# A change to a kernel

A Trainium2 kernel in raw Bass. Each change is traced through the code before it is run; then its result is given, and at the end why.

## The inputs

From the reference program:

~~~python
kernel_name = 'mk_seq_postln_d1_jaxref_r4_5a2d15'
_drawn_inputs = setup_inputs
def setup_inputs(seed: int=0):
    np.random.seed(seed)
    _w = jnp.asarray
    def _L0_attn_setup():
        import jax, jax.numpy as jnp
        import numpy as np
        DIM = 256
        HEADS = 16
        HEAD_DIM = DIM // HEADS
        B, N = (2, 512)
        SCALE = 1.0 / np.float32(np.sqrt(DIM))
        def _split_heads(t):
            b, n, _ = t.shape
            return jnp.moveaxis(t.reshape(b, n, HEADS, HEAD_DIM), 2, 0)
        key = jax.random.key(seed)
        ks = jax.random.split(key, 9)
        s = 0.02
        return {'x': jax.random.normal(ks[0], (B, N, DIM), dtype=jnp.float32), 'Wq': jax.random.normal(ks[1], (DIM, DIM), dtype=jnp.float32) * s, 'bq': jax.random.normal(ks[2], (DIM,), dtype=jnp.float32) * s, 'Wk': jax.random.normal(ks[3], (DIM, DIM), dtype=jnp.float32) * s, 'bk': jax.random.normal(ks[4], (DIM,), dtype=jnp.float32) * s, 'Wv': jax.random.normal(ks[5], (DIM, DIM), dtype=jnp.float32) * s, 'bv': jax.random.normal(ks[6], (DIM,), dtype=jnp.float32) * s, 'Wo': jax.random.normal(ks[7], (DIM, DIM), dtype=jnp.float32) * s, 'bo': jax.random.normal(ks[8], (DIM,), dtype=jnp.float32) * s}
    _L0_attn_in = _L0_attn_setup()
    def _L0_ffn_setup():
        import jax, jax.numpy as jnp
        import numpy as np
        DIM = 256
        HIDDEN = 768
        SCALE = 1.0 / 127.0
        def _dequant(w_int, dtype):
            return w_int.astype(dtype) * jnp.asarray(SCALE, dtype)
        key = jax.random.key(seed)
        k_x, k_g, k_u, k_d = jax.random.split(key, 4)
        x = jax.random.normal(k_x, (4, 512, DIM), dtype=jnp.float32)
        w_gate = jax.random.randint(k_g, (HIDDEN, DIM), -127, 128, dtype=jnp.int32)
        w_up = jax.random.randint(k_u, (HIDDEN, DIM), -127, 128, dtype=jnp.int32)
        w_down = jax.random.randint(k_d, (DIM, HIDDEN), -127, 128, dtype=jnp.int32)
        return {'x': x, 'w_gate': w_gate, 'w_up': w_up, 'w_down': w_down}
    _L0_ffn_in = _L0_ffn_setup()
    _d = {'L0_attn_x': _L0_attn_in['x'], 'L0_attn_Wq': _L0_attn_in['Wq'], 'L0_attn_bq': _L0_attn_in['bq'], 'L0_attn_Wk': _L0_attn_in['Wk'], 'L0_attn_bk': _L0_attn_in['bk'], 'L0_attn_Wv': _L0_attn_in['Wv'], 'L0_attn_bv': _L0_attn_in['bv'], 'L0_attn_Wo': _L0_attn_in['Wo'], 'L0_attn_bo': _L0_attn_in['bo'], 'L0_ffn_w_gate': _L0_ffn_in['w_gate'], 'L0_ffn_w_up': _L0_ffn_in['w_up'], 'L0_ffn_w_down': _L0_ffn_in['w_down']}
    _x0 = _d['L0_attn_x']
    _d['L0_attn_x'] = jax.random.normal(jax.random.fold_in(jax.random.key(seed), 1), (16, 1024, 256), dtype=_x0.dtype)
    del _x0
    return _d
def setup_inputs(seed=0):
    import zlib
    import numpy as np
    out = dict(_drawn_inputs(seed))
    spreads = {}
    factors = {'L0_attn_Wq': 8.0,
     'L0_attn_bq': 8.0,
     'L0_attn_Wk': 8.0,
     'L0_attn_bk': 8.0,
     'L0_attn_Wv': 8.0,
     'L0_attn_bv': 6.011,
     'L0_attn_Wo': 5.493}
    for name, (base, spread) in spreads.items():
        noise = np.random.default_rng([zlib.crc32(name.encode()), seed]).standard_normal(out[name].shape)
        drawn = base * np.exp(spread * noise) if base else spread * noise
        out[name] = jnp.asarray(drawn.astype(out[name].dtype))
    for name, factor in factors.items():
        out[name] = (out[name] * factor).astype(out[name].dtype)
    return out
~~~

## The kernel

This version passes the check below. Parts that the changes do not touch are left out, as marked.

~~~python
from contextlib import ExitStack
import concourse.bass as bass
from concourse import mybir
F32 = mybir.dt.float32
F16 = mybir.dt.float16
BF16 = mybir.dt.bfloat16
I32 = mybir.dt.int32
ALU = mybir.AluOpType
ACT = mybir.ActivationFunctionType
AX_X = mybir.AxisListType.X
RMAX = bass.bass_isa.ReduceOp.max
P = 128
BATCHES = 16
TOKENS = 1024
DIM = 256
HIDDEN = 768
HEADS = 16
HEAD_DIM = DIM // HEADS
TILES = TOKENS // P
CHUNKS = DIM // P
HCHUNKS = HIDDEN // P
HALF = 512
HALVES = TOKENS // HALF
TPH = TILES // HALVES
GROUP = 4
GROUPS = HEADS // GROUP
# ... lines 27 to 39 left out
ROWS = len(Q_PARTS) * HEAD_DIM
SHIFT_ROWS = 3
# ... lines 42 to 53 stand in the diff
POST = len(POST_FILLS)
AT = {what: f for f, what in enumerate(POST_FILLS)}
# ... lines 56 to 58 left out
def build(nc, x, Wq, bq, Wk, bk, Wv, bv, Wo, bo, w_gate, w_up, w_down, out):
    ctx = ExitStack()
    with ctx:
        def sb(name, shape, dt=F32):
            return ctx.enter_context(nc.sbuf_tensor(name, shape, dt))
        def sem(name):
            return ctx.enter_context(nc.semaphore(name))
# ... lines 66 to 70 left out
        x_res = sb("x_res", [P, TILES, DIM])
        xT = sb("xT", [P, CHUNKS, TOKENS])
        parts = sb("parts", [P, 2, 3, TOKENS], BF16)
        rest = sb("rest", [P, 2, HALF])
        squares = sb("squares", [P, 4, TOKENS], BF16)
        inv = sb("inv", [P, HALVES, HALF])
        inv_swapped = sb("inv_swapped", [P, HALVES, HALF])
        outT = sb("outT", [P, GROUPS, TOKENS])
        h32 = sb("h32", [P, 2, HALF])
        WqT = sb("WqT", [P, CHUNKS, DIM])
        WkT = sb("WkT", [P, CHUNKS, DIM])
        WvT = sb("WvT", [P, CHUNKS, DIM])
        WoT = sb("WoT", [P, GROUPS, DIM])
        gateT = sb("gateT", [P, 3, CHUNKS * HIDDEN], BF16)
# ... lines 85 to 91 stand in the diff
        norms = sb("norms", [P, QK])
        norm2 = sb("norm2", [P, 2])
# ... lines 94 to 127 left out
        down_raw = flat[:, 5120:6656].rearrange("p (c n) -> p c n", c=CHUNKS)
        wo_plain = flat[:, 6656:7168]
        w_rest = [flat[:, 7168:7680], flat[:, 7680:8192]]
        psum = ctx.enter_context(nc.psum_tensor("psum", [P, 8, HALF], F32))
        bank = [psum[:, i, :] for i in range(8)]
# ... lines 133 to 138 stand in the diff
        consts_ready = sem("consts_ready")
# ... lines 140 to 146 stand in the diff
        norm2_ready, norm2_reduced, flag_ready = sem("norm2_ready"), sem("norm2_reduced"), sem("flag_ready")
        gen_fill, gen_free = sem("gen_fill"), sem("gen_free")
        shift_ready, shift_loaded = sem("shift_ready"), sem("shift_loaded")
        scores_ready, probs_ready, pv_done = sem("scores_ready"), sem("probs_ready"), sem("pv_done")
        inv_ready, swapped_ready, acc_free = sem("inv_ready"), sem("swapped_ready"), sem("acc_free")
        post_fill, post_free = sem("post_fill"), sem("post_free")
        x1_hi_ready, tanh_ready, h_hi_ready, h_lo_ready = sem("x1_hi_ready"), sem("tanh_ready"), sem("h_hi_ready"), sem("h_lo_ready")
        stats_ready, rstd_ready, x1_ready, y_ready = sem("stats_ready"), sem("rstd_ready"), sem("x1_ready"), sem("y_ready")
        out_stored = sem("out_stored")
# ... lines 156 to 159 left out
        def _(sp):
            for n, w in enumerate((Wq, Wk, Wv, Wo)):
                sp.dma_start(w4_raw[:, n, :, :], w.rearrange("(c p) k -> p c k", p=P)).then_inc(weights_loaded, 16)
# ... lines 163 to 172 stand in the diff
            for head in range(HEADS):
                c, r = head // CHEADS, (head % CHEADS) * HEAD_DIM
                g, to = head // GROUP, (head % GROUP) * VW + (head % 2) * HEAD_DIM
                sp.dma_start(WoT[to:to + HEAD_DIM, g, :], wo_plain[r:r + HEAD_DIM, c * DIM:(c + 1) * DIM]
                             ).then_inc(wo_placed, 16)
            def store_parts(b, idx):
                sp.wait_ge(lo_ready, QK * b + 2 * idx + 2)
                sp.wait_ge(squares_ready, QK * b + 2 * idx + 2)
                sp.dma_start(parts_dram[b, idx].rearrange("j p n -> p j n"), parts[:, idx % 2, :, :]
                             ).then_inc(parts_stored[idx % 2], 16)
            def load_stack(b, g):
                slot, c, at = g % 2, g // 2, (g % 2) * GROUP
# ... lines 185 to 190 left out
            def load_shift(b, g):
                sp.wait_ge(shift_ready, GROUPS * b + g + 1)
                for r in range(SHIFT_ROWS):
                    sp.dma_start(kstack[ROWS + r:ROWS + r + 1, g % 2, :, :].rearrange("o h (t n) -> o (h t) n", t=TILES),
                                 shift_parts[:, r, :]).then_inc(shift_loaded, 16)
            for idx in range(4):
                store_parts(0, idx)
            for s in range(2):
                sp.wait_ge(parts_stored[s], 32)
            load_stack(0, 0)
            load_shift(0, 0)
# ... lines 202 to 211 stand in the diff
                sp.dma_start(x_res[:, :, :], x_v[b]).then_inc(x_res_loaded, 16)
                load_shift(b, 1)
                if not last:
                    store_parts(b + 1, 0)
                sp.wait_ge(scores_ready, UNITS * b + GROUP * TILES)
                load_stack(b, 2)
                if not last:
# ... lines 219 to 222 left out
                sp.wait_ge(scores_ready, UNITS * b + 2 * GROUP * TILES)
# ... lines 224 to 227 left out
                if not last:
                    sp.wait_ge(scores_ready, UNITS * b + 3 * GROUP * TILES)
                    for s in range(2):
                        sp.wait_ge(parts_stored[s], 32 * (b + 2))
                    load_stack(b + 1, 0)
                    load_shift(b + 1, 0)
                    sp.wait_ge(scores_ready, UNITS * (b + 1))
                    load_stack(b + 1, 1)
                for s in range(2):
                    sp.wait_ge(y_ready, 4 * b + 2 * (s + 1))
# ... lines 238 to 243 left out
            sp.wait_ge(out_stored, 32 * BATCHES)
        @block.gpsimd
        def _(pool):
            step = 0
            def then(ins):
                nonlocal step
                step += 1
                ins.then_inc(pool_step, 1)
                pool.wait_ge(pool_step, step)
            then(nc.gpsimd.memset(ident[:, :], 0.0))
            nc.gpsimd.affine_select(out=ident[:, :], in_=ident[:, :], compare_op=ALU.not_equal, fill=1.0, base=0,
                                    pattern=[[-1, P]], channel_multiplier=1).then_inc(consts_ready, 1)
# ... lines 256 to 259 left out
            nc.gpsimd.affine_select(out=blk, in_=blk, compare_op=ALU.is_ge, fill=0.0, base=HEAD_DIM - 1,
                                    pattern=[[HEAD_DIM, CHEADS], [0, HEAD_DIM]], channel_multiplier=-1
                                    ).then_inc(consts_ready, 1)
            nc.gpsimd.memset(v[:, :, :, HEAD_DIM:2 * HEAD_DIM], 1.0).then_inc(consts_ready, 1)
            nc.gpsimd.memset(WoT[:, :, :], 0.0).then_inc(wo_zeroed, 1)
            then(nc.gpsimd.memset(minus_half[:, :], -0.5))
            then(nc.gpsimd.memset(eps[:, :], EPS))
            then(nc.gpsimd.memset(margin[:, :], NORM_MARGIN))
# ... lines 268 to 282 stand in the diff
                nc.gpsimd.tensor_tensor(norm2_safe[:, :], norm2[:, :], margin[:, :], ALU.mult)
                pool.drain()
                nc.gpsimd.partition_all_reduce(norm2_all[:, :], norm2_safe[:, :], P, RMAX).then_inc(norm2_reduced, 1)
            def make_rstd(b, j, which):
                tiles = slice(2 * j, 2 * j + 2)
                n = TILES * b + 4 * which + j
                pool.wait_ge(stats_ready, n + 1)
                nc.gpsimd.tensor_tensor(vareps[:, tiles], meanvar[:, tiles, 1], eps[:, tiles], ALU.add
                                        ).then_inc(pool_step, 1)
                pool.wait_ge(pool_step, n + 1 + setup_steps)
                nc.gpsimd.tensor_tensor(rstd[:, tiles], vareps[:, tiles], minus_half[:, tiles], ALU.pow
                                        ).then_inc(rstd_ready, 1)
            def batch(b, last):
                pool.wait_ge(x_res_loaded, 16 * (b + 1))
                nc.gpsimd.tensor_tensor(x_res[:, :, :], x_res[:, :, :],
# ... lines 298 to 304 stand in the diff
                    hf, hc = g // HCHUNKS, g % HCHUNKS
                    pool.wait_ge(h_hi_ready, 2 * HCHUNKS * b + g + 1)
                    nc.gpsimd.tensor_tensor(hT[hf][1][:, hc, :], h32[:, g % 2, :], hT[hf][0][:, hc, :], ALU.subtract
# ... lines 308 to 315 stand in the diff
            batch(BATCHES - 1, True)
# ... lines 317 to 334 stand in the diff
                for u in range(UNITS):
                    k, h = u // GROUP, u % GROUP
                    act.wait_ge(scores_ready, UNITS * b + u + 1)
                    if h == 0 and k >= 2:
                        act.wait_ge(pv_done, 2 * STEPS * b + 2 * (k - 1))
                    nc.scalar.activation(probs[:, k % 2, h, :], scores[u % 2].rearrange("p a n -> p (a n)"), ACT.Exp,
# ... lines 341 to 350 stand in the diff
                    act.wait_ge(post_fill, POST * b + f + 1)
                    nc.scalar.activation(x1T[0][:, c, hf * HALF:(hf + 1) * HALF], bank[f % 4], ACT.Copy
                                         ).then_inc(x1_hi_ready, 1)
                def tanh(g):
                    f = AT["gate", g]
                    act.wait_ge(post_fill, POST * b + f + 1)
# ... lines 357 to 366 left out
                for g in range(2 * HCHUNKS):
# ... lines 368 to 370 left out
                    if g == 1:
                        for n in range(2, 4):
# ... lines 373 to 380 stand in the diff
            batch(0, True, False)
            with act.Fori(1, BATCHES - 1) as b:
# ... lines 383 to 385 left out
        def _(dve):
            steps = 0
            def then(ins):
                nonlocal steps
                steps += 1
                ins.then_inc(dve_step, 1)
                dve.wait_ge(dve_step, steps)
            nc.vector.memset(qstack[ROWS:ROWS + SHIFT_ROWS, :, :, :], 1.0).then_inc(consts_ready, 1)
            then(nc.vector.memset(rowmax[:, :], 0.0))
            for f, t in enumerate((wo_plain, WqT, WkT, WvT)):
                dve.wait_ge(setup_fill, f + 1)
                o = t if f == 0 else t[:, :, :].rearrange("p c n -> p (c n)")
                nc.vector.tensor_copy(o, bank[f % 4]).then_inc(setup_free, 1)
# ... lines 399 to 403 left out
            for t in (gateT, upT, downT):
                for i in range(3):
# ... lines 406 to 408 left out
                    ins = nc.vector.tensor_tensor(w_rest[0], bank[f % 4], t[:, 0, cols], ALU.subtract)
                    ins.then_inc(setup_free, 1)
# ... lines 411 to 416 left out
            then(nc.vector.tensor_scalar(wtmp[:, 0:1], wmax[:, 0:1], wmax[:, 1:2], None, ALU.mult))
            then(nc.vector.reciprocal(wtmp[:, 1:2], wtmp[:, 0:1]))
            then(nc.vector.tensor_scalar(h_scale[:, :], wtmp[:, 1:2], H_SCALE, None, ALU.mult))
            then(nc.vector.tensor_scalar(down_scale[:, :], wtmp[:, 0:1], 0.5 * W_SCALE ** 3 / H_SCALE, None, ALU.mult))
# ... lines 421 to 434 stand in the diff
                        dve.wait_ge(lo_ready, QK * b + j - 1)
# ... lines 436 to 459 stand in the diff
                                        ALU.is_ge).then_inc(flag_ready, 1)
            general = dve.alloc_register("dve_general")
            def prepare_shift(n, first=False):
                with dve.If_eq(general, 1):
                    dve.sem_inc(gen_free, 2)
                    with dve.Fori(0, GROUP) as h:
                        for w in range(TILES * HALVES):
                            dve.wait_ge(gen_fill, GEN_FILL * n + TILES * HALVES * h + w + 1)
                            nc.vector.tensor_reduce(halfmax[:, bass.ds(TILES * HALVES * h + w, 1)], bank[RING + w % 2],
                                                    AX_X, ALU.max).then_inc(gen_free, 1)
                    dve.drain()
                    nc.vector.tensor_reduce(rowmax[:, 0:GROUP * TILES],
                                            halfmax[:, :].rearrange("p (n f) -> p n f", f=HALVES), AX_X, ALU.max
                                            ).then_inc(gen_free, 1)
                    R = GROUP * TILES
                    dve.wait_ge(gen_fill, GEN_FILL * (n + 1))
                    nc.vector.tensor_scalar(shift[0:R, 0, :], bank[RING][0:R, 0:P], -1.0, None, ALU.mult)
                    dve.drain()
                    if not first:
                        dve.wait_ge(shift_loaded, 16 * SHIFT_ROWS * n)
                    nc.vector.tensor_copy(shift_parts[:, 0, :], shift[0:R, 0, :])
                    dve.drain()
                    nc.vector.tensor_tensor(shift[0:R, 1, :], shift[0:R, 0, :], shift_parts[:, 0, :], ALU.subtract)
                    dve.drain()
                    nc.vector.tensor_copy(shift_parts[:, 1, :], shift[0:R, 1, :])
                    dve.drain()
                    nc.vector.tensor_tensor(shift_parts[:, 2, :], shift[0:R, 1, :], shift_parts[:, 1, :],
                                            ALU.subtract).then_inc(shift_ready, 1)
                with dve.Else():
                    dve.sem_inc(gen_free, GEN_FREE)
                    if not first:
                        dve.wait_ge(shift_loaded, 16 * SHIFT_ROWS * n)
                    nc.vector.memset(shift_parts[:, :, :], 0.0).then_inc(shift_ready, 1)
            swap = [(i + HEAD_DIM) % VW for i in range(VW)]
            def take_group(b, g):
                for hf in range(HALVES):
                    n = 2 * GROUPS * b + 2 * g + hf + 1
                    dve.wait_ge(pv_done, 2 * STEPS * b + 2 * (TILES * (g + 1) - 1) + hf + 1)
                    nc.vector.reciprocal(inv[:, hf, :], bank[ACC + hf]).then_inc(inv_ready, 1)
                    dve.drain()
                    nc.vector.stream_shuffle(inv_swapped[:, hf, :], inv[:, hf, :], swap).then_inc(swapped_ready, 1)
                    dve.wait_ge(swapped_ready, n)
                    nc.vector.tensor_tensor(outT[:, g, hf * HALF:(hf + 1) * HALF], bank[ACC + hf],
                                            inv_swapped[:, hf, :], ALU.mult).then_inc(acc_free, 1)
            def add_and_stats(b, what, j, scale):
                f = AT[what, j]
                tiles = x_res[:, 2 * j:2 * j + 2, :].rearrange("p t d -> p (t d)")
                dve.wait_ge(post_fill, POST * b + f + 1)
                nc.vector.scalar_tensor_tensor(out=tiles, in0=bank[f % 4], scalar=scale, in1=tiles, op0=ALU.mult,
                                               op1=ALU.add).then_inc(post_free, 1)
# ... lines 510 to 512 left out
                dve.drain()
                for i in range(2):
                    ins = nc.vector.bn_aggr(meanvar[:, 2 * j + i, :], stats[:, 2 * j + i, :])
                ins.then_inc(stats_ready, 1)
            def normalise(b, j, which, done):
                dve.wait_ge(rstd_ready, TILES * b + 4 * which + j + 1)
                for i in range(2):
                    t = 2 * j + i
                    ins = nc.vector.tensor_scalar(x_res[:, t, :], x_res[:, t, :], meanvar[:, t, 0:1],
                                                  rstd[:, t:t + 1], ALU.subtract, ALU.mult)
                ins.then_inc(done, 1)
            def post(b):
# ... lines 525 to 530 left out
                def gate(g):
                    f = AT["gate", g]
                    dve.wait_ge(tanh_ready, 2 * HCHUNKS * b + g + 1)
                    nc.vector.scalar_tensor_tensor(out=gated[g % 2], in0=tanh_out[g % 2], scalar=1.0, in1=bank[f % 4],
                                                   op0=ALU.add, op1=ALU.mult).then_inc(post_free, 1)
                    dve.wait_ge(post_fill, POST * b + f + 2)
                    dve.wait_ge(post_free, POST * b + f + 1)
                    if g >= 2:
                        dve.wait_ge(h_lo_ready, 2 * HCHUNKS * b + g - 1)
# ... lines 540 to 546 stand in the diff
                        normalise(b, j - 1, 0, x1_ready)
                normalise(b, 3, 0, x1_ready)
# ... lines 549 to 555 left out
                for j in range(4):
                    add_and_stats(b, "down", j, down_scale[:, 0:1])
                    if j >= 1:
# ... lines 559 to 564 stand in the diff
                        dve.wait_ge(flag_ready, b + 2)
                    if k % TILES == 0 and k:
                        take_group(b, k // TILES - 1)
                    if k == RELOAD and not last:
# ... lines 569 to 585 stand in the diff
            prepare_shift(0, True)
            batch(0, True, False)
            with dve.Fori(1, BATCHES - 1) as b:
                batch(b, False, False)
# ... lines 590 to 596 stand in the diff
            pe.wait_ge(consts_ready, 4)
            pe.wait_ge(weights_loaded, 16 * 4)
            tiles = []
            for n in (3, 0, 1, 2):
                tiles += [w4_raw[:, n, o, k * P:(k + 1) * P] for k in range(CHUNKS) for o in range(CHUNKS)]
            for raw in (gate_raw, up_raw):
                tiles += [raw[:, hc, k * P:(k + 1) * P] for k in range(CHUNKS) for hc in range(HCHUNKS)]
            tiles += [down_raw[:, c, hc * P:(hc + 1) * P] for hc in range(HCHUNKS) for c in range(CHUNKS)]
            fills = len(tiles) // 4
            for f in range(fills):
                if f == 4:
                    pe.wait_ge(wmax_ready, 1)
                if f >= 4:
                    pe.wait_ge(setup_free, f - 3)
# ... lines 611 to 647 stand in the diff
                slot = g % 2
                kflat = kstack[0:ROWS, slot, :, :].rearrange("r h n -> r (h n)")
                qflat = qstack[0:ROWS, slot, :, :].rearrange("r h n -> r (h n)")
                with pe.If_eq(general, 1):
                    with pe.Fori(0, GROUP) as h:
                        for w in range(TILES * HALVES):
                            t, hf = w // HALVES, w % HALVES
                            if w == 0:
                                stack_here(n, slot, b, g)
                                pe.wait_ge(work_free, work_done)
                            pe.wait_ge(gen_free, GEN_FREE * n + TILES * HALVES * h + w + 1)
                            mm(bank[RING + w % 2], kflat[:, bass.ds(TOKENS * h + P * t, P)],
                               qflat[:, bass.ds(TOKENS * h + HALF * hf, HALF)], True, True).then_inc(gen_fill, 1)
                    pe.wait_ge(gen_free, GEN_FREE * (n + 1))
                    flip(bank[RING][:, 0:P], rowmax[:, :]).then_inc(gen_fill, 1)
                    pe.wait_ge(shift_ready, n + 1)
# ... lines 664 to 672 stand in the diff
                    if t == 0 and h == 0:
                        stack_here(GROUPS * b + g, g % 2, b, g)
                        pe.wait_ge(shift_loaded, 16 * SHIFT_ROWS * (GROUPS * b + g + 1))
                    if u >= 2:
                        pe.wait_ge(probs_ready, UNITS * b + u - 1)
                    for hf in range(HALVES):
                        ins = mm(scores[u % 2][:, hf, :], qstack[:, g % 2, h, t * P:(t + 1) * P],
                                 kstack[:, g % 2, h, hf * HALF:(hf + 1) * HALF], True, True)
                    ins.then_inc(scores_ready, 1)
                def products(k, hf):
                    g, t = k // TILES, k % TILES
                    if hf == 0:
                        pe.wait_ge(probs_ready, UNITS * b + GROUP * (k + 1))
                    if t == 0 and (g >= 1 or not first):
                        pe.wait_ge(acc_free, 2 * GROUPS * b + 2 * (g - 1) + hf + 1)
                    for h in range(GROUP):
                        at = (h % 2) * HEAD_DIM
# ... lines 690 to 696 stand in the diff
                    if k:
                        products(k - 1, 0)
# ... lines 699 to 702 left out
                    if k == RELOAD and not last:
                        pe.reg_load(general, flag[0:1, 0:1])
# ... lines 705 to 726 stand in the diff
                        return POST * b + f + 1
                    for what, n in POST_FILLS[AT["gate", 0]:]:
                        f = AT[what, n]
                        o = bank[f % 4]
                        pe.wait_ge(post_free, POST * b + f - 3)
                        if what == "x1T":
                            ins = flip_x1(f, n)
                        elif what in ("gate", "up"):
# ... lines 735 to 739 left out
                            for m, (k, i, part) in enumerate(terms):
                                at = k * HIDDEN + hc * P
                                ins = mm(o, w[:, part, at:at + P], x1T[i][:, k, hf * HALF:(hf + 1) * HALF],
                                         m == 0, m == len(terms) - 1)
                        else:
                            hf = n // 2
                            pe.wait_ge(h_lo_ready, 2 * HCHUNKS * b + HCHUNKS * (hf + 1))
                            for s in range(2):
# ... lines 748 to 750 left out
                                for m, (hc, i, part) in enumerate(terms):
                                    ins = mm(o[:, s * DIM:(s + 1) * DIM], hT[hf][i][:, hc, t * P:(t + 1) * P],
                                             downT[:, part, hc * DIM:(hc + 1) * DIM], m == 0, m == len(terms) - 1)
                        ins.then_inc(post_fill, 1)
                def flip_x1(f, n):
                    hf, c = n // 2, n % 2
                    pe.wait_ge(x1_ready, 4 * b + 2 * hf + 2)
# ... lines 758 to 773 stand in the diff
                    flip_x1(f, n).then_inc(post_fill, 1)
                with pe.If_eq(wide_weights, 1):
# ... lines 776 to 788 stand in the diff
                attention(b, first, last)
                post(b, last)
# ... lines 791 to 811 left out
~~~

## The check

Each version is built for the chip and then run in the instruction-level simulator with its race detector on. The run must end, and the outputs must be finite and agree with the reference within bounds. A version can fail by a data race, a semaphore race, a deadlock, NaN or inf, wrong values, a read of memory that it has not written, or a refusal by the build. The simulator fills memory that was never written with NaN and refuses most reads of bytes that still belong to an earlier tile. The race detector takes semaphore waits and drains, with what follows from them, as order. Queue order serves between TensorE's matmuls and transposes, except in the row-tile case below; on another engine it does not order a compute instruction's write after an earlier compute instruction's read, whatever the distance. It also counts as data races, when nothing orders them, two engines on one PSUM bank and 32-partition quadrant, reads included; two matmuls from different row tiles of one tiling mode into one bank and quadrant; and two Pool instructions in which different Q7 cores both read or both write the same 16 partitions, the cores being counted from each operand's start partition. A wait on an engine's compute instruction covers its earlier compute instructions. Most reads of SBUF or PSUM bytes last written under another tensor's name are refused, padding included.

## Change 1, to the kernel above

~~~diff
--- before.py
+++ after.py
@@ -42,12 +42,23 @@
 UNITS = HEADS * TILES
 STEPS = GROUPS * TILES
 PREPARE = 4
-T0, QK0, N0, V0, WORK = 0, 4, 12, 20, 24
-QK = N0 - QK0
-STEP_OF = {**{T0 + i: 2 + i for i in range(4)}, **{QK0 + i: 6 + i for i in range(8)},
-           **{N0 + i: 15 + i for i in range(8)}}
+QK = 8
+NEXT_ITEMS = ([(-1, "xT", 0), (-1, "xT", 1), (0, "xT", 2), (0, "xT", 3)] + [(2 + j, "qk", j) for j in range(QK)]
+              + [(16 + j // 2, "norm", j) for j in range(QK)] + [(STEPS, "v", j) for j in range(4)])
+OUT_ITEMS = [(TILES * (g + 1) + 3 + j, "out", 4 * g + j) for g in range(GROUPS - 1) for j in range(4)]
+FIRST = [item[1:] for item in NEXT_ITEMS]
+ITEMS = sorted(NEXT_ITEMS + OUT_ITEMS, key=lambda item: item[0])
+LAST_ITEMS = OUT_ITEMS
 DECIDE = 24
 RELOAD = 28
+def base(b):
+    return len(FIRST) + len(ITEMS) * b
+def freed(b):
+    return len(FIRST) - 4 + (len(ITEMS) - 4) * b
+def place(items, kind, n):
+    return [item[-2:] for item in items].index((kind, n))
+def before(items, step):
+    return sum(item[0] < step for item in items)
 POST_FILLS = ([("out", j) for j in range(4)] + [("x1T", 0), ("x1T", 1)]
               + [(w, g) for g in range(2) for w in ("gate", "up")] + [("x1T", 2), ("x1T", 3)]
               + [(w, g) for g in range(2, 2 * HCHUNKS) for w in ("gate", "up")] + [("down", j) for j in range(4)])
@@ -85,7 +96,7 @@
         upT = sb("upT", [P, 3, CHUNKS * HIDDEN], BF16)
         downT = sb("downT", [P, 3, HCHUNKS * DIM], BF16)
         bqk = sb("bqk", [P, 4])
-        bv_all = sb("bv_all", [P, DIM])
+        bv_col = sb("bv_col", [P, CHUNKS])
         bo_all = sb("bo_all", [P, DIM])
         ident = sb("ident", [P, P])
         blocks = sb("blocks", [P, P], BF16)
@@ -133,6 +144,7 @@
         scores = [psum[:, 2 * s:2 * s + 2, :] for s in range(2)]
         ACC, RING = 4, 6
         parts_dram = nc.dram_tensor("parts_dram", (BATCHES, 4, 3, P, TOKENS), BF16, kind="Internal").ap()
+        bv_spread, wo_bv_made, bo_ready = sem("bv_spread"), sem("wo_bv_made"), sem("bo_ready")
         weights_loaded, ints_loaded, biases_loaded = sem("weights_loaded"), sem("ints_loaded"), sem("biases_loaded")
         wmax_ready, wmax_reduced, wide_ready = sem("wmax_ready"), sem("wmax_reduced"), sem("wide_ready")
         wo_zeroed, wo_placed = sem("wo_zeroed"), sem("wo_placed")
@@ -140,7 +152,7 @@
         pool_step, dve_step = sem("pool_step"), sem("dve_step")
         setup_fill, setup_free = sem("setup_fill"), sem("setup_free")
         x_pre_loaded, x_res_loaded, x_res_biased = sem("x_pre_loaded"), sem("x_res_loaded"), sem("x_res_biased")
-        work_fill, work_free = sem("work_fill"), sem("work_free")
+        work_fill, work_free, v_free = sem("work_fill"), sem("work_free"), sem("v_free")
         hi_ready, mid_ready, lo_ready, squares_ready = sem("hi_ready"), sem("mid_ready"), sem("lo_ready"), sem("squares_ready")
         parts_stored = [sem("parts_stored0"), sem("parts_stored1")]
         stack_loaded = [sem("stack_loaded0"), sem("stack_loaded1")]
@@ -163,10 +175,10 @@
             for dst, w in ((gate_raw, w_gate), (up_raw, w_up), (down_raw, w_down)):
                 sp.dma_start(dst.bitcast(I32), w.rearrange("(c p) k -> p c k", p=P)).then_inc(ints_loaded, 16)
             sp.dma_start(x_pre[:, :, :], x_v[0]).then_inc(x_pre_loaded, 16)
-            with nc.allow_non_contiguous_dma(reason="two bias vectors, once"):
+            with nc.allow_non_contiguous_dma(reason="three bias vectors, once"):
                 sp.dma_start(bqk[:, 0:2], bq.rearrange("(c p) -> p c", p=P)).then_inc(biases_loaded, 16)
+                sp.dma_start(bv_col[:, :], bv.rearrange("(c p) -> p c", p=P)).then_inc(biases_loaded, 16)
                 sp.dma_start(bqk[:, 2:4], bk.rearrange("(c p) -> p c", p=P)).then_inc(biases_loaded, 16)
-            sp.dma_start(bv_all[:, :], bv.partition_broadcast(P)).then_inc(biases_loaded, 16)
             sp.dma_start(bo_all[:, :], bo.partition_broadcast(P)).then_inc(biases_loaded, 16)
             sp.wait_ge(setup_free, 4)
             sp.wait_ge(wo_zeroed, 1)
@@ -202,10 +214,10 @@
             load_stack(0, 1)
             def batch(b, first, last):
                 if not last:
-                    if not first:
-                        sp.wait_ge(work_fill, WORK * b + QK0)
+                    if first:
+                        sp.wait_ge(work_fill, place(FIRST, "xT", 3) + 1)
                     else:
-                        sp.wait_ge(work_fill, QK0)
+                        sp.wait_ge(work_fill, base(b - 1) + place(ITEMS, "xT", 3) + 1)
                     sp.dma_start(x_pre[:, :, :], x_v[b + 1]).then_inc(x_pre_loaded, 16)
                 if not first:
                     sp.wait_ge(out_stored, 32 * b)
@@ -268,15 +280,13 @@
             pool.wait_ge(wmax_ready, 1)
             nc.gpsimd.partition_all_reduce(wmax_all[:, :], wmax[:, :], P, RMAX).then_inc(wmax_reduced, 1)
             setup_steps = step
-            def split(b, first):
+            def split(b):
                 for j in range(QK):
                     s, idx, hf = j % 2, j // 2, j % 2
                     cols = slice(hf * HALF, (hf + 1) * HALF)
                     pool.wait_ge(mid_ready, QK * b + j + 1)
                     nc.gpsimd.tensor_tensor(parts[:, idx % 2, 2, cols], rest[:, s, :], parts[:, idx % 2, 1, cols],
                                             ALU.subtract).then_inc(lo_ready, 1)
-                    if j == 0 and not first:
-                        pool.wait_ge(work_free, WORK * (b - 1) + V0)
                     nc.gpsimd.tensor_tensor(squares[:, idx, cols], parts[:, idx % 2, 0, cols],
                                             parts[:, idx % 2, 0, cols], ALU.mult).then_inc(squares_ready, 1)
                 pool.wait_ge(norm2_ready, b + 1)
@@ -298,7 +308,7 @@
                                         bo_all[:, :].unsqueeze(1).to_broadcast([P, TILES, DIM]), ALU.add
                                         ).then_inc(x_res_biased, 1)
                 if not last:
-                    split(b + 1, False)
+                    split(b + 1)
                 for j in range(4):
                     make_rstd(b, j, 0)
                 for g in range(2 * HCHUNKS):
@@ -308,8 +318,8 @@
                                             ).then_inc(h_lo_ready, 1)
                 for j in range(4):
                     make_rstd(b, j, 1)
-            pool.wait_ge(biases_loaded, 64)
-            split(0, True)
+            split(0)
+            pool.wait_ge(bo_ready, 1)
             batch(0, False)
             with pool.Fori(1, BATCHES - 1) as b:
                 batch(b, False)
@@ -317,18 +327,27 @@
         @block.scalar
         def _(act):
             act.wait_ge(biases_loaded, 64)
-            def hi(b, j, first):
-                idx, hf, f = j // 2, j % 2, QK0 + j
-                act.wait_ge(work_fill, WORK * b + f + 1)
+            def hi(b, j, start, at, first):
+                idx, hf = j // 2, j % 2
+                act.wait_ge(work_fill, start + at + 1)
                 if hf == 0 and not (first and idx < 2):
                     act.wait_ge(parts_stored[idx % 2], 32 * b + 16 * (idx // 2))
-                nc.scalar.activation(parts[:, idx % 2, 0, hf * HALF:(hf + 1) * HALF], bank[RING + f % 2],
+                nc.scalar.activation(parts[:, idx % 2, 0, hf * HALF:(hf + 1) * HALF], bank[RING + at % 2],
                                      ACT.Identity, bias=bqk[:, idx:idx + 1]).then_inc(hi_ready, 1)
-            def mid(b, j):
+            def mid(j, n):
                 idx, hf = j // 2, j % 2
-                act.wait_ge(work_free, WORK * b + QK0 + j + 1)
+                act.wait_ge(work_free, n + 1)
                 nc.scalar.activation(parts[:, idx % 2, 1, hf * HALF:(hf + 1) * HALF], rest[:, j % 2, :],
                                      ACT.Copy).then_inc(mid_ready, 1)
+            def copy_v(j, start, at):
+                act.wait_ge(work_fill, start + at + 1)
+                for i in range(2):
+                    vt = v[:, 2 * j + i, :, :].rearrange("p r (e d) -> p r e d", e=3)
+                    ins = nc.scalar.activation(
+                        vt[:, :, 0:3:2, :],
+                        bank[RING + at % 2][:, i * DIM:(i + 1) * DIM].rearrange("p (r e d) -> p r e d", e=2, d=HEAD_DIM),
+                        ACT.Copy)
+                ins.then_inc(v_free, 1)
             def attention(b, first, last):
                 if not first:
                     act.wait_ge(post_free, POST * b)
@@ -341,10 +360,16 @@
                                          scale=SCORE_SCALE).then_inc(probs_ready, 1)
                     if last:
                         continue
-                    if h == 1 and k - 1 - STEP_OF[QK0] in range(QK):
-                        hi(b + 1, k - 1 - STEP_OF[QK0], False)
-                    if h == 3 and k - 1 - STEP_OF[QK0] in range(QK):
-                        mid(b + 1, k - 1 - STEP_OF[QK0])
+                    for n, (s, kind, j) in enumerate(ITEMS):
+                        if kind == "qk" and s == k - 1:
+                            if h == 1:
+                                hi(b + 1, j, base(b), n, False)
+                            if h == 3:
+                                mid(j, freed(b) + n)
+                if not last:
+                    act.wait_ge(pv_done, 2 * STEPS * (b + 1))
+                    for j in range(4):
+                        copy_v(j, base(b), place(ITEMS, "v", j))
             def post(b):
                 def x1_hi(n):
                     f, hf, c = AT["x1T", n], n // 2, n % 2
@@ -373,8 +398,10 @@
                             x1_hi(n)
                 h_hi(2 * HCHUNKS - 1)
             for j in range(QK):
-                hi(0, j, True)
-                mid(0, j)
+                hi(0, j, 0, place(FIRST, "qk", j), True)
+                mid(j, place(FIRST, "qk", j))
+            for j in range(4):
+                copy_v(j, 0, place(FIRST, "v", j))
             def batch(b, first, last):
                 attention(b, first, last)
                 post(b)
@@ -421,14 +448,20 @@
             then(nc.vector.tensor_reduce(wtmp[:, 2:3], wmax[:, :], AX_X, ALU.max))
             nc.vector.tensor_scalar(wide[:, :], wtmp[:, 2:3], W_EXACT, None, ALU.is_gt).then_inc(wide_ready, 1)
             dve.wait_ge(biases_loaded, 64)
-            def take_work(b, f, first):
-                o = bank[RING + f % 2]
-                if f < QK0:
-                    hf, c = (f - T0) // 2, (f - T0) % 2
-                    dve.wait_ge(work_fill, WORK * b + f + 1)
+            dve.wait_ge(consts_ready, 4)
+            for c in range(CHUNKS):
+                ins = nc.vector.tensor_scalar(rest[:, 0, c * P:(c + 1) * P], ident[:, :], 0.0, bv_col[:, c:c + 1],
+                                              ALU.mult, ALU.add)
+            ins.then_inc(bv_spread, 1)
+            dve.wait_ge(wo_bv_made, 1)
+            nc.vector.tensor_tensor(bo_all[:, :], bank[ACC][:, 0:DIM], bo_all[:, :], ALU.add).then_inc(bo_ready, 1)
+            def take_work(b, kind, j, n, bank_of, first):
+                o = bank[RING + bank_of]
+                if kind == "xT":
+                    hf, c = j // 2, j % 2
+                    dve.wait_ge(work_fill, n + 1)
                     nc.vector.tensor_copy(xT[:, c, hf * HALF:(hf + 1) * HALF], o).then_inc(work_free, 1)
-                elif f < N0:
-                    j = f - QK0
+                elif kind == "qk":
                     idx, hf = j // 2, j % 2
                     dve.wait_ge(hi_ready, QK * b + j + 1)
                     if j >= 2 or not first:
@@ -436,24 +469,20 @@
                     nc.vector.scalar_tensor_tensor(out=rest[:, j % 2, :], in0=o, scalar=bqk[:, idx:idx + 1],
                                                    in1=parts[:, idx % 2, 0, hf * HALF:(hf + 1) * HALF],
                                                    op0=ALU.add, op1=ALU.subtract).then_inc(work_free, 1)
-                elif f < V0:
-                    dve.wait_ge(work_fill, WORK * b + f + 1)
-                    nc.vector.tensor_reduce(norms[:, f - N0:f - N0 + 1], o, AX_X, ALU.max).then_inc(work_free, 1)
-                    if f == V0 - 1:
-                        dve.wait_ge(work_free, WORK * b + V0)
+                elif kind == "norm":
+                    dve.wait_ge(work_fill, n + 1)
+                    nc.vector.tensor_reduce(norms[:, j:j + 1], o, AX_X, ALU.max).then_inc(work_free, 1)
+                    if j == QK - 1:
+                        dve.drain()
                         nc.vector.tensor_reduce(norm2[:, :], norms[:, :].rearrange("p (t j) -> p t j", t=2), AX_X,
                                                 ALU.max).then_inc(norm2_ready, 1)
-                else:
-                    if first and f == V0:
-                        dve.wait_ge(consts_ready, 4)
-                    dve.wait_ge(work_fill, WORK * b + f + 1)
-                    for i in range(2):
-                        vt = v[:, 2 * (f - V0) + i, :, :].rearrange("p r (e d) -> p r e d", e=3)
-                        ins = nc.vector.tensor_tensor(
-                            vt[:, :, 0:3:2, :],
-                            o[:, i * DIM:(i + 1) * DIM].rearrange("p (r e d) -> p r e d", e=2, d=HEAD_DIM),
-                            bv_all[:, :].rearrange("p (r e d) -> p r e d", e=2, d=HEAD_DIM), ALU.add)
-                    ins.then_inc(work_free, 1)
+                elif kind == "out":
+                    if j == 0:
+                        dve.wait_ge(x_res_biased, b + 1)
+                    dve.wait_ge(work_fill, n + 1)
+                    i = 2 * (j % 4)
+                    tiles = x_res[:, i:i + 2, :].rearrange("p t d -> p (t d)")
+                    nc.vector.tensor_tensor(tiles, o, tiles, ALU.add).then_inc(work_free, 1)
             def decide(b):
                 dve.wait_ge(norm2_reduced, b + 1)
                 nc.vector.tensor_scalar(flag[:, :], norm2_all[:, 0:1], norm2_all[:, 1:2], NORM_LIMIT, ALU.mult,
@@ -540,7 +569,6 @@
                     nc.vector.scalar_tensor_tensor(out=h32[:, g % 2, :], in0=gated[g % 2], scalar=h_scale[:, 0:1],
                                                    in1=bank[(f + 1) % 4], op0=ALU.mult, op1=ALU.mult
                                                    ).then_inc(post_free, 1)
-                dve.wait_ge(x_res_biased, b + 1)
                 for j in range(4):
                     add_and_stats(b, "out", j, 1.0)
                     if j >= 1:
@@ -559,6 +587,12 @@
                         normalise(b, j - 1, 1, y_ready)
                 normalise(b, 3, 1, y_ready)
             def batch(b, first, last):
+                items = LAST_ITEMS if last else ITEMS
+                def take_items(step):
+                    for n, (s, kind, j) in enumerate(items):
+                        if s == step:
+                            take_work(b if kind == "out" else b + 1, kind, j, base(b) + n, n % 2, False)
+                take_items(-1)
                 for k in range(STEPS):
                     if k == DECIDE and not last:
                         decide(b + 1)
@@ -569,17 +603,11 @@
                         dve.reg_load(general, flag[0:1, 0:1])
                     if k % TILES == PREPARE and not (last and k // TILES == GROUPS - 1):
                         prepare_shift(GROUPS * b + k // TILES + 1)
-                    if not last:
-                        for f in range(V0):
-                            if STEP_OF[f] == k:
-                                take_work(b + 1, f, False)
+                    take_items(k)
                 take_group(b, GROUPS - 1)
-                if not last:
-                    for f in range(V0, WORK):
-                        take_work(b + 1, f, False)
                 post(b)
-            for f in range(WORK):
-                take_work(0, f, True)
+            for n, (kind, j) in enumerate(FIRST):
+                take_work(0, kind, j, n, n % 2, True)
             decide(0)
             dve.wait_ge(flag_ready, 1)
             dve.reg_load(general, flag[0:1, 0:1])
@@ -590,7 +618,7 @@
             batch(BATCHES - 1, False, True)
         @block.tensor
         def _(pe):
-            def mm(o, lhsT, rhs, start, stop, skip=False):
+            def mm(o, lhsT, rhs, start, stop):
                 return nc.tensor.matmul(o, lhsT, rhs, start=start, stop=stop)
             def flip(o, src):
                 return nc.tensor.transpose(o, src, ident[:, :])
@@ -611,37 +639,55 @@
                 for i in range(4):
                     ins = flip(bank[f % 4][:, i * P:(i + 1) * P], tiles[4 * f + i])
                 ins.then_inc(setup_fill, 1)
+            pe.wait_ge(bv_spread, 1)
+            for c in range(CHUNKS):
+                ins = mm(bank[ACC][:, 0:DIM], rest[:, 0, c * P:(c + 1) * P], wo_plain[:, c * DIM:(c + 1) * DIM],
+                         c == 0, c == CHUNKS - 1)
+            ins.then_inc(wo_bv_made, 1)
             general = pe.alloc_register("pe_general")
             wide_weights = pe.alloc_register("pe_wide")
-            def do_work(b, f, first):
-                o = bank[RING + f % 2]
-                if f >= 2 or not first:
-                    pe.wait_ge(work_free, WORK * b + f - 1)
-                if f < QK0:
-                    hf, c = (f - T0) // 2, (f - T0) % 2
-                    if f == T0:
+            def do_work(b, items, at, start, v_before):
+                kind, j = items[at][-2:]
+                o = bank[RING + at % 2]
+                if at >= 2 and items[at - 2][-2] != "v":
+                    pe.wait_ge(work_free, start + at - 1)
+                elif at >= 2:
+                    pe.wait_ge(v_free, v_before + items[at - 2][-1] + 2)
+                elif items is not FIRST:
+                    pe.wait_ge(v_free, v_before + at)
+                if kind == "xT":
+                    hf, c = j // 2, j % 2
+                    if j == 0:
                         pe.wait_ge(x_pre_loaded, 16 * (b + 1))
                     for i in range(TPH):
                         ins = flip(o[:, i * P:(i + 1) * P], x_pre[:, hf * TPH + i, c * P:(c + 1) * P])
-                elif f < N0:
-                    idx, hf = (f - QK0) // 2, (f - QK0) % 2
+                elif kind == "qk":
+                    idx, hf = j // 2, j % 2
                     w, c = (WqT, WkT)[idx // 2], idx % 2
-                    if f == QK0:
-                        pe.wait_ge(work_free, WORK * b + QK0)
+                    if j == 0:
+                        pe.wait_ge(work_free, start + place(items, "xT", 3) + 1)
                     for k in range(CHUNKS):
                         ins = mm(o, w[:, k, c * P:(c + 1) * P], xT[:, k, hf * HALF:(hf + 1) * HALF],
                                  k == 0, k == CHUNKS - 1)
-                elif f < V0:
-                    j = f - N0
+                elif kind == "norm":
                     pe.wait_ge(squares_ready, QK * b + j + 1)
                     ins = mm(o, blocks[:, :], squares[:, j // 2, (j % 2) * HALF:(j % 2 + 1) * HALF], True, True)
-                else:
+                elif kind == "v":
                     for i in range(2):
-                        t = 2 * (f - V0) + i
+                        t = 2 * j + i
                         for k in range(CHUNKS):
                             ins = mm(o[:, i * DIM:(i + 1) * DIM], xT[:, k, t * P:(t + 1) * P], WvT[:, k, :],
                                      k == 0, k == CHUNKS - 1)
+                elif kind == "out":
+                    ins = project(b, j // 4, j % 4, o)
                 ins.then_inc(work_fill, 1)
+            def project(b, g, j, o):
+                if j % 2 == 0:
+                    pe.wait_ge(acc_free, 2 * GROUPS * b + 2 * g + j // 2 + 1)
+                for i in range(2):
+                    t = 2 * j + i
+                    ins = mm(o[:, i * DIM:(i + 1) * DIM], outT[:, g, t * P:(t + 1) * P], WoT[:, g, :], True, True)
+                return ins
             def stack_here(n, slot, b, g):
                 pe.wait_ge(stack_loaded[slot], 16 * LOADS * (2 * b + g // 2 + 1))
             def prepare_shift(n, b, g, work_done):
@@ -664,9 +710,14 @@
                 with pe.Else():
                     pe.sem_inc(gen_fill, GEN_FILL)
             def attention(b, first, last):
+                items = LAST_ITEMS if last else ITEMS
+                def do_items(step):
+                    for n, (s, kind, j) in enumerate(items):
+                        if s == step:
+                            do_work(b if kind == "out" else b + 1, items, n, freed(b), 4 * b + 3)
+                do_items(-1)
                 if not first:
                     pe.wait_ge(post_free, POST * b)
-                pe.wait_ge(work_free, WORK * (b + 1))
                 def score(u):
                     k, h = u // GROUP, u % GROUP
                     g, t = k // TILES, k % TILES
@@ -690,7 +741,6 @@
                         ins = mm(bank[ACC + hf][VW * h:VW * (h + 1), :], v[:, t, (g * GROUP + h) // 2, at:at + VW],
                                  probs[:, k % 2, h, hf * HALF:(hf + 1) * HALF], t == 0, t == TILES - 1)
                     ins.then_inc(pv_done, 1)
-                done = 0
                 for k in range(STEPS):
                     score(GROUP * k)
                     score(GROUP * k + 1)
@@ -705,22 +755,23 @@
                     g = k // TILES
                     if k % TILES == PREPARE and not (last and g == GROUPS - 1):
                         nb = b if g < GROUPS - 1 else b + 1
-                        prepare_shift(GROUPS * b + g + 1, nb, (g + 1) % GROUPS, WORK * (b + 1) + done)
-                    if not last:
-                        for f in range(V0):
-                            if STEP_OF[f] == k:
-                                do_work(b + 1, f, False)
-                                done = f + 1
-                        if k == RELOAD - 1:
-                            pe.wait_ge(flag_ready, b + 2)
-                if not last:
-                    do_work(b + 1, V0, False)
-                    do_work(b + 1, V0 + 1, False)
+                        prepare_shift(GROUPS * b + g + 1, nb, (g + 1) % GROUPS, freed(b) + before(items, k))
+                    do_items(k)
+                    if k == RELOAD - 1 and not last:
+                        pe.wait_ge(flag_ready, b + 2)
                 products(STEPS - 1, 0)
                 products(STEPS - 1, 1)
-                if not last:
-                    do_work(b + 1, V0 + 2, False)
-                    do_work(b + 1, V0 + 3, False)
+                def tail(j):
+                    if not last:
+                        do_work(b + 1, items, place(items, "v", j), freed(b), 4 * b + 3)
+                tail(0)
+                tail(1)
+                pe.wait_ge(probs_ready, UNITS * (b + 1))
+                for j in range(4):
+                    project(b, GROUPS - 1, j, bank[j]).then_inc(post_fill, 1)
+                    if j == 1:
+                        tail(2)
+                        tail(3)
             def post(b, last):
                 def feed_forward(w_parts):
                     def ready(f):
@@ -758,16 +809,6 @@
                     for i in range(TPH):
                         ins = flip(bank[f % 4][:, i * P:(i + 1) * P], x_res[:, hf * TPH + i, c * P:(c + 1) * P])
                     return ins
-                pe.wait_ge(probs_ready, UNITS * (b + 1))
-                for j in range(4):
-                    if j % 2 == 0:
-                        pe.wait_ge(acc_free, 2 * GROUPS * b + 2 * (GROUPS - 1) + j // 2 + 1)
-                    for i in range(2):
-                        t = 2 * j + i
-                        for g in range(GROUPS):
-                            ins = mm(bank[j][:, i * DIM:(i + 1) * DIM], outT[:, g, t * P:(t + 1) * P], WoT[:, g, :],
-                                     g == 0, g == GROUPS - 1)
-                    ins.then_inc(post_fill, 1)
                 for n in range(2):
                     f = AT["x1T", n]
                     pe.wait_ge(post_free, POST * b + f - 3)
@@ -776,13 +817,14 @@
                     feed_forward(3)
                 with pe.Else():
                     feed_forward(1)
-            for f in range(WORK):
-                do_work(0, f, True)
+            for n in range(len(FIRST)):
+                do_work(0, FIRST, n, 0, -1)
             pe.wait_ge(wide_ready, 1)
             pe.wait_ge(flag_ready, 1)
             pe.reg_load(wide_weights, wide[0:1, 0:1])
             pe.reg_load(general, flag[0:1, 0:1])
-            prepare_shift(0, 0, 0, WORK)
+            pe.wait_ge(v_free, 4)
+            prepare_shift(0, 0, 0, freed(0))
             pe.wait_ge(setup_free, fills)
             pe.wait_ge(wo_placed, 16 * HEADS)
             def batch(b, first, last):
~~~

### Trace

1. Hunks in order.
 - Constants: NEXT_ITEMS, OUT_ITEMS, ITEMS, `base`, `freed`, `place`, `before` replace STEP_OF and WORK.
 - SBUF and semaphores: `bv_col` replaces `bv_all`; `bv_spread`, `wo_bv_made`, `bo_ready` and `v_free` are new.
 - SP: bv is loaded as columns; the x_pre reload uses new work_fill thresholds.
 - Pool: the squares wait goes; `bo_ready` replaces `biases_loaded`.
 - ACT: `hi` and `mid` are re-indexed; `copy_v` fills v from the RING banks.
 - DVE: bo_all is folded with Wo·bv through rest and bank ACC; `take_work` has kinds, with "out" adding into x_res; the norms wait becomes a drain; the x_res_biased wait moves.
 - PE: Wo·bv matmuls; `do_work` by kind; `project`; the tail projects group 3 into banks 0–3; the attention-start work_free wait goes.

2. Numbers. FIRST has 4+8+8+4 = 24 entries, and OUT_ITEMS has 12 (steps 11–14, 19–22, 27–30). ITEMS has 36: xT n=0–3, qk 4–11, out0–3 12–15, norm 16–23, out4–7 24–27, out8–11 28–31, v 32–35. The stable sort puts norm 6 and 7 before out4 at step 19. base(b)=24+36b is even, and `n % 2`, taken from the item's place in its list, agrees on PE, DVE and ACT. Releases on work_free number 20, then 32 per batch, and freed(b)=20+32b matches.

3. Do the release waits in `do_work` name the right bank? In FIRST, at=20 waits work_free 19 (norm 6, same bank), and at=22 waits v_free -1+0+2=1. In batch b, at=34 waits v_free 4b+5, where 4+4b copies came earlier, so it is v0's copy. At=0 waits 4b+3 (v2, even bank), and at=1 waits 4b+4. In the last batch at=0 and 1 wait 63 and 64 of a total 64. All are exact.

4. Does removing `pe.wait_ge(work_free, WORK * (b + 1))` leave v unguarded? In batches 1–14, `do_items(-1)` waits v_free 4b+4. For batch 0, `pe.wait_ge(v_free, 4)` stands before prepare_shift. LAST_ITEMS has nothing at step -1, so batch 15 has no v_free wait before its first products. There `products` waits `probs_ready, UNITS * b + GROUP * (k + 1)`, an ACT increment issued after batch 14's copy_v, and that covers the copies. Its shift preparation at step 4 touches RING only after those waits too.

5. May copy_v overwrite v under the old products? `act.wait_ge(pv_done, 2 * STEPS * (b + 1))` covers all 64 products per batch. The copy writes e=0 and 2 and leaves the ones at e=1. ACT may read PSUM, and the access pattern is the one DVE used. PE tail(0) and tail(1) need only work_free 31 and 32 of the batch. The v2 fill needs v0's copy, which needs the products PE has already issued. No cycle.

6. xT: DVE writes new xT after work_fill for a transpose that PE issued after the v matmuls; the Trainium skill's tensor-engine page has matmuls finishing in program order. x_pre: SP at b waits base(b-1)+4, exactly xT3 of batch b, then loads b+1; PE waits 16(b+2), and that many loads exist. SP reaches this after batch b-1's y_ready, which needs only post(b-1), already passed by PE before `do_items(-1)`. No cycle.

7. The qk items move from steps 6–13 to 2–9. Does ACT block on parts_stored? Idx 2 (j=4) at k=7 needs store 0, which follows load_shift(b,1), made ready at step 4. Idx 3 (j=6) at k=9 needs store 1. SP passes scores for steps 0–7, then load_stack(b,2), then enters `if not last:`; the lines inside are left out. Were store 1 behind load_shift(b,2), which waits for step 12, ACT would hang at k=9. The visible `if not last:` right after load_stack is where next-batch work belongs, with no printed shift load ahead of it, so nothing printed shows a hang. Store 1 needs j=3's lo, whose mid runs at k=6.

8. DVE qk j at step j+2 waits lo_ready for j-2, whose mid is at k=j+1, h=3. PE's scores for that step do not need the waiting item. This progresses.

9. Squares: the removed Pool wait protected the norm matmuls' reads. Now mid_ready ← work_free of the new qk ← work_fill of the new qk, and PE issued that after the old norms. Ordered. norms → norm2 has `dve.drain()`; next batch's norms write comes after `decide` waits norm2_reduced.

10. x_res: out0 waits x_res_biased b+1, so the Pool bias precedes it; later outs follow on the same engine. Is the DVE read-after-write ordered? Out item n waits work_fill, and PE filled n after work_free for n-2, so the same tile's earlier add (n-12 or n-4) is covered. For the last batch, items 10 and 11 have no later ring fill; but PE's group-3 `project` waits acc_free from take_group(b,3), issued later on DVE, before post_fill lets `add_and_stats` run. take_group also drains.

11. outT: out0 at step 11 needs acc_free 8b+1, produced at DVE step 8; j=2 waits 8b+2 for the second half. Tiles 2j and 2j+1 lie in the half waited for. The next outT write follows a pv_done of a later PE instruction. Each `project` matmul starts and stops in one shot over disjoint 256-column halves. Group 3 goes to banks 0–3 after `probs_ready, UNITS * (b + 1)`, so Exp has left them.

12. Shift preparation: at k=4, `before` gives 6; at 12, 13; at 20, 25; at 28, 29; in the last batch 0, 1 and 5. Each equals the items PE has issued, so RING is free if the general branch is taken.

13. Bias fold. biases_loaded reaches 64 from four DMAs. rest[:,0,0:256] = ident·0+bv, with ident finite behind consts_ready 4. matmul(lhsT=rest, rhs=wo_plain) gives the sum of bv[cP+k]·WoT on every row; wo_plain comes from fill 0 in (k,o) order, so columns match. Softmax weights sum to one, so adding Wo·bv to bo equals adding bv to v. Bank ACC is unused by the `f % 4` setup fills. PE's first products come after DVE work_free increments later than the bank read. Pool waits bo_ready. rest is rewritten by DVE only after wo_bv_made. The lines naming what aliases `flat` are left out. ACT's later work waits on PE fills issued after this read, so an overwrite of wo_plain by ACT, such as probs, is ordered.

14. Operands: the DVE adds take one PSUM and one SBUF input; tensor_scalar takes an immediate and a [P,1] pointer. No GpSimd operand is in PSUM. SBUF shrinks by the bv_all width.

15. Weighing. No fault is found in counts, banks or order. The riskiest new access is the last batch's read of v without a v_free wait, closed by `probs_ready`, and next the read-modify-write of x_res, closed by acc_free and post_fill. The residual doubt is the unseen place of store 1. The forecast is that the version passes.

Verdict before the run: it passes the check (chance of passing: 85 in 100).

### Result

The version passed the check.

## Why change 1 passed

A near version failed with a semaphore race:

~~~text
SemaphoreRace: Activation (I-926) increments semaphore 120:work_free from 20 to 21 and is not ordered after DVE (I-2666)'s wait for it >= 20, which can be met by DVE (I-2664) (incremented it to 20) and also by this update: on hardware the wait may pass after either.
~~~

From that version to this one (the hunks that bear on the fault; 6 others are left out):

~~~diff
--- before.py
+++ after.py
@@ -54,4 +54,6 @@
 def base(b):
     return len(FIRST) + len(ITEMS) * b
+def freed(b):
+    return len(FIRST) - 4 + (len(ITEMS) - 4) * b
 def place(items, kind, n):
     return [item[-2:] for item in items].index((kind, n))
@@ -151,5 +153,5 @@
         setup_fill, setup_free = sem("setup_fill"), sem("setup_free")
         x_pre_loaded, x_res_loaded, x_res_biased = sem("x_pre_loaded"), sem("x_res_loaded"), sem("x_res_biased")
-        work_fill, work_free = sem("work_fill"), sem("work_free")
+        work_fill, work_free, v_free = sem("work_fill"), sem("work_free"), sem("v_free")
         hi_ready, mid_ready, lo_ready, squares_ready = sem("hi_ready"), sem("mid_ready"), sem("lo_ready"), sem("squares_ready")
         parts_stored = [sem("parts_stored0"), sem("parts_stored1")]
@@ -346,5 +348,5 @@
                         bank[RING + at % 2][:, i * DIM:(i + 1) * DIM].rearrange("p (r e d) -> p r e d", e=2, d=HEAD_DIM),
                         ACT.Copy)
-                ins.then_inc(work_free, 1)
+                ins.then_inc(v_free, 1)
             def attention(b, first, last):
                 if not first:
@@ -472,5 +474,5 @@
                     nc.vector.tensor_reduce(norms[:, j:j + 1], o, AX_X, ALU.max).then_inc(work_free, 1)
                     if j == QK - 1:
-                        dve.wait_ge(work_free, n + 1)
+                        dve.drain()
                         nc.vector.tensor_reduce(norm2[:, :], norms[:, :].rearrange("p (t j) -> p t j", t=2), AX_X,
                                                 ALU.max).then_inc(norm2_ready, 1)
@@ -645,8 +647,13 @@
             general = pe.alloc_register("pe_general")
             wide_weights = pe.alloc_register("pe_wide")
-            def do_work(b, kind, j, n, bank_of, xT_done, first=False):
-                o = bank[RING + bank_of]
-                if not first:
-                    pe.wait_ge(work_free, n - 1)
+            def do_work(b, items, at, start, v_before):
+                kind, j = items[at][-2:]
+                o = bank[RING + at % 2]
+                if at >= 2 and items[at - 2][-2] != "v":
+                    pe.wait_ge(work_free, start + at - 1)
+                elif at >= 2:
+                    pe.wait_ge(v_free, v_before + items[at - 2][-1] + 2)
+                elif items is not FIRST:
+                    pe.wait_ge(v_free, v_before + at)
                 if kind == "xT":
                     hf, c = j // 2, j % 2
~~~

The easiest place to break is the hand-over of the RING banks. ACT now frees the v fills in `copy_v`, while DVE frees every other item in `take_work`. If both count on one semaphore, an increment by ACT can meet a wait meant for DVE's count.

The near version did this with `ins.then_inc(work_free, 1)` in `copy_v`. FIRST has 4 + 8 + 8 = 20 entries before its v items, so norm 7 brings work_free to 20, and DVE then waited `dve.wait_ge(work_free, n + 1)` with n = 19. ACT's first copy waits only for its PE fill, not for that DVE wait or for norm 7's increment. The message shows this: Activation lifts work_free from 20 to 21, unordered after DVE's wait for 20. That the pair is norm 7's wait and the first copy of the prologue is likely; the values fit, but no source line is printed.

The rule comes from the message: a wait is refused when a second update that could also meet it is ordered neither after it nor after the increments it counted. Here `ins.then_inc(v_free, 1)` leaves work_free to DVE alone and v_free to ACT alone. PE picks by the previous user of the bank: `if at >= 2 and items[at - 2][-2] != "v":`. Because work_free skips v items, counts use `freed(b)`, and `dve.drain()` replaces the wait whose n + 1 no longer fits.

On a chip. No chip run of this version is shown, and a pass in the simulator leaves that open.

The trace in hindsight. The forecast was right. Step 3 decided most of it: work_free 19 and v_free 1 in FIRST, 4b+5 in a batch, 63 and 64 of 64 at the end all recount. Step 2's 36 items and step 12's 6, 13, 25, 29 and 0, 1, 5 also recount. But no step asked whether ACT and DVE may raise one semaphore, which is the near version's fault; step 9 treats `dve.drain()` only as data order, and step 15 names the v read as riskiest instead. Step 14 is false in "SBUF shrinks by the bv_all width": `bv_col` adds CHUNKS = 2 columns, so the net is 256 - 2 = 254 float columns. Steps 7 and 13 rested on left-out lines (store 1's place, what aliases `flat`); the pass settles both in the simulator.

To carry over. When a change moves part of a bank's release to another engine, check for each wait on the shared counter whether an increment of the second engine that could also meet it is ordered after it or after the increments it counted; if not, one cure, taken here, is to give each engine its own semaphore and recount every threshold.
